# A change to a kernel

A Trainium2 kernel in raw Bass. Each change is traced through the code before it is run; then its result is given, and at the end why.

## The inputs

From the reference program:

~~~python
kernel_name = 'mk_hybrid_d1_jaxref_r8_07c625'
~~~

The reference program's inputs, by name, type and shape:

~~~text
L0_attn_a_x: float32 [16, 256, 128]
L0_attn_a_wq: float32 [128, 128]
L0_attn_a_wk: float32 [128, 128]
L0_attn_a_wv: float32 [128, 128]
L0_attn_b_w_q: float32 [16, 64, 128]
L0_attn_b_w_k: float32 [16, 64, 128]
L0_attn_b_w_v: float32 [16, 64, 128]
L0_attn_b_w_o: float32 [1024, 128]
L0_ffn_W1: float32 [8, 128, 512]
L0_ffn_b1: float32 [8, 512]
L0_ffn_W2: float32 [8, 512, 128]
L0_ffn_b2: float32 [8, 128]
L0_ffn_Wr: float32 [128, 8]
L0_ffn_br: float32 [8]
~~~

## The kernel

This version passes the check below. Parts that the changes do not touch are left out, as marked.

~~~python
from contextlib import ExitStack
import numpy as np
import concourse.bass as bass
from concourse import mybir
F32 = mybir.dt.float32
F32R = mybir.dt.float32r
BF16 = mybir.dt.bfloat16
I32 = mybir.dt.int32
ALU = mybir.AluOpType
ACT = mybir.ActivationFunctionType
AX = mybir.AxisListType
P = 128
NB, M, D = 16, 256, 128
TPB = M // P
NT = NB * TPB
H, DK = 16, 64
NPAIR = H // 2
E, F = 8, 512
FC = F // P
GROUPS = 2
GB = NB // GROUPS
GT = GB * TPB
NJ = GT + E - 1
NL = GROUPS * NJ
DI = D + 1
NONE = GT * P
W1W = F + FC
W2W = FC * D + D
RING = 4
EPS = 1e-5
SCALE_A = float(1.0 / np.sqrt(np.float32(D)))
SCALE_B = float(1.0 / np.sqrt(np.float32(DK)))
MASKED, HIGHEST = -3.0e38, 3.4e38
LENT = 20
XCHUNKS = ((0, 4), (4, NJ))
C_ID, C_UP, C_ONE = 0, P, 2 * P
C_ZERO, C_MASK = 3 * P, 4 * P
C_E8 = 5 * P
C_SCAN = C_E8 + E
C_TILE = C_SCAN + E * GT
C_W = C_TILE + NJ * E
def one_pass(ap):
    return ap.bitcast(F32R)
def ds(i, n=1):
    return bass.ds(i, n)
def fixed(v):
    return isinstance(v, int)
def wait(eng, sem, value):
    if not fixed(value) or value > 0:
        eng.wait_ge(sem, value)
def peeled(body, first, last, n=2):
    for s in range(first, last):
        body(s, s % n)
QUADS = NPAIR // 2
S_BANKS, T_BANK, QK_BANK, OUT_BANK, V_BANK = (0, 1, 2, 3), 4, 5, 6, 7
ONCE_BANK = S_BANKS[1]
def expert_steps(eng, step, first=0, beside=None):
    second, tail = NJ // RING * RING, NL // RING * RING
    peeled(step, first, 2 * RING, RING)
    peeled(step, 2 * RING, second, RING)
    peeled(step, second, second + RING, RING)
    peeled(step, second + RING, tail, RING)
    for s in range(tail, NL + 5):
        step(s, s % RING)
        if beside is not None and NL <= s < NL + 4:
            beside(s - NL)
def has(b, n=NB):
    return not fixed(b) or 0 <= b < n
def build(nc, ids, x, wqk_a, wv_a, rope, w_q, w_k, wv_b, w_o, W1, b1t, W2, b2, Wr, br, cst, out):
    ctx = ExitStack()
    with ctx:
        def sb(name, shape, dt=F32):
            return ctx.enter_context(nc.sbuf_tensor(name, shape, dt))
        def sem(name):
            return ctx.enter_context(nc.semaphore(name))
        xs_dram = [nc.dram_tensor(f"xs_dram{k}", [P * NJ, DI], F32, kind="Internal").ap() for k in range(4)]
        yt_dram = [nc.dram_tensor(f"yt_dram{k}", [NONE + P * NJ, D], F32, kind="Internal").ap() for k in range(4)]
        X = sb("X", [P, NT, D])
        idle = sb("idle", [P, 512], BF16)
        CST = sb("CST", [P, C_W])
        ident = CST[:, C_ID:C_ID + P]
        upperb = sb("upperb", [P, P], BF16)
        onesb = sb("onesb", [P, P], BF16)
        half = sb("half", [P, TPB])
        WQK = sb("WQK", [P, 4, D])
        WVA = sb("WVA", [P, D])
        ROPE = sb("ROPE", [P, 2, 2 * M])
        WQKh, WQKl = (sb(n, [P, 2, H * DK]) for n in ("WQKh", "WQKl"))
        WVBh, WVBl = (sb(n, [P, H * DK]) for n in ("WVBh", "WVBl"))
        WO = sb("WO", [P, NPAIR, D])
        W1S = sb("W1S", [P, E, W1W])
        W2S = sb("W2S", [P, E, W2W])
        WRS = sb("WRS", [P, E])
        BRS = sb("BRS", [P, E])
        LN = {}
# ... lines 96 to 103 left out
        TOK = sb("TOK", [P, NT, DI])
        XY = sb("XY", [P, NL, DI])
# ... lines 106 to 108 left out
        xnT = sb("xnT", [P, 2, M])
        rot = w1b1[:, :, 0:2 * M]
        qks = lent[:, 4 * TPB * M:4 * TPB * M + 2 * M]
        qk = sb("qk", [P, 2, 2, M])
        va = sb("va", [P, 2, TPB, D])
        nbF = sb("nbF", [P, 2, TPB])
        mxa, nba, rsa, ria = (sb(n, [P, 2, TPB]) for n in ("mxa", "nba", "rsa", "ria"))
        pa = lent[:, 0:2 * TPB * M].rearrange("p (a b m) -> p a b m", a=2, b=TPB)
        pTa = lent[:, 2 * TPB * M:4 * TPB * M].rearrange("p (a b m) -> p a b m", a=2, b=TPB)
        xh, xl = (sb(n, [P, 2, M]) for n in ("xh", "xl"))
        nbb, rsb, rib = (sb(n, [P, 4, TPB]) for n in ("nbb", "rsb", "rib"))
        pb = sb("pb", [P, 4, 3 * P])
        pT = sb("pT", [P, 4, 3 * P])
        vb = sb("vb", [P, 2, TPB, H * DK])
        yT = sb("yT", [P, 2, NPAIR, M])
        WQKB = yT[:, 0].rearrange("p a m -> p (a m)").rearrange("p (a c) -> p a c", a=2)
        WVB = pb.rearrange("p a b -> p (a b)")[:, 0:H * DK]
# ... lines 126 to 129 left out
        LG = sb("LG", [P, NT, E])
        GATE = sb("GATE", [P, NT])
        IDS = sb("IDS", [P, NT + NJ], I32)
        POS = sb("POS", [P, NT], I32)
        TE = sb("TE", [P, NL], I32)
# ... lines 135 to 156 left out
        PS = ctx.enter_context(nc.psum_tensor("PS", [P, 8, 512], F32))
        s_cst, s_x0, s_x1, s_wa, s_wb, s_wr, s_w1, s_w2, s_xs0 = (
            sem(n) for n in ("cst_in", "x_first_in", "x_rest_in", "w_attn_a_in", "w_attn_b_in", "w_router_in",
                             "w1_in", "w2_in", "xs_zeroed"))
        s_castb, s_zero, s_idle = sem("consts_cast"), sem("zeros_set"), sem("idle_set")
        (a_xT_ps, a_xT, a_qk_ps, a_qks, a_sin, a_rot, a_rope, a_v_ps, a_v, a_scores, a_max, a_nb, a_exp, a_rinv, a_pT_ps, a_pT,
         a_out_ps, a_x) = (sem("a_" + n) for n in (
             "xT_ps", "xT", "qk_ps", "qks", "sin", "rot", "rope", "v_ps", "v", "scores", "max", "nb", "exp", "rinv", "pT_ps", "pT",
             "out_ps", "x"))
        r_xT_ps, r_xT, r_lg_ps, r_lg = (sem("r_" + n) for n in ("xT_ps", "xT", "lg_ps", "lg"))
        s_nbF = sem("lnF_shift")
        r_step, r_exp, r_pre_ps = (sem("r_" + n) for n in ("step", "exp", "pre_ps"))
# ... lines 169 to 185 left out
        def _(sp):
            xv = x.rearrange("b (t p) d -> p (b t) d", p=P)
            sp.dma_start(CST[:, :], cst).then_inc(s_cst, 16)
            sp.dma_start(IDS[:, :], ids).then_inc(s_ids, 16)
            sp.dma_start(X[:, 0:4, :], xv[:, 0:4, :]).then_inc(s_x0, 16)
            sp.dma_start(WQK[:, :, :], wqk_a).then_inc(s_wa, 16)
            sp.dma_start(ROPE[:, :, :], rope).then_inc(s_wa, 16)
            sp.dma_start(WVA[:, :], wv_a).then_inc(s_wa, 16)
            sp.dma_start(WRS[:, :], Wr).then_inc(s_wr, 16)
            sp.dma_start(BRS[:, :], br.rearrange("(a e) -> a e", a=1).to_broadcast([P, E])).then_inc(s_wr, 16)
            sp.dma_start(X[:, 4:NT, :], xv[:, 4:NT, :]).then_inc(s_x1, 16)
            sp.wait_ge(s_zero, 3)
            for k in range(4):
                sp.dma_start(xs_dram[k].rearrange("(p j) d -> p j d", p=P), XY[:, 0:NJ, :]).then_inc(s_xs0, 16)
            sp.dma_start(W1S[:, :, 0:F], W1.rearrange("e d f -> d e f")).then_inc(s_w1, 16)
            sp.dma_start(W1S[:, :, F:W1W], b1t).then_inc(s_w1, 16)
            for c in range(FC):
                sp.dma_start(W2S[:, :, c * D:(c + 1) * D],
                             W2[:, c * P:(c + 1) * P, :].rearrange("e p d -> p e d")).then_inc(s_w2, 16)
            sp.dma_start(W2S[:, :, FC * D:W2W], b2.rearrange("(a e) d -> a e d", a=1).to_broadcast([P, E, D])
                         ).then_inc(s_w2, 16)
# ... lines 207 to 233 left out
        def _(pool):
# ... lines 235 to 263 left out
            def attn_a(s, u):
                if has(s - 4):
                    rstd(LN["F"], s - 4, u)
                if has(s):
                    rstd(LN["A"], s, u)
                b = s - 1
                if has(b):
                    pool.wait_ge(a_qks, b + 1)
                    wait(pool, a_rope, b)
                    if fixed(b) and b == 0:
                        pool.wait_ge(s_wa, 48)
                    nc.gpsimd.tensor_tensor(rot[:, 1, :], qks[:, :], ROPE[:, 1, :], ALU.mult).then_inc(a_sin, 1)
            peeled(attn_a, 0, 8)
            peeled(attn_a, 8, ROUTE0_AT - 1)
            attn_a(ROUTE0_AT - 1, 0)
# ... lines 279 to 286 left out
            for t in range(GT):
                pool.wait_ge(f_in, SCATTER_PACE[0][t])
                scatter(1, t)
            def attn_b(s, u, more=None):
# ... lines 291 to 326 left out
        def _(act):
            def router_copy(n, slot, bank):
                act.wait_ge(r_xT_ps, n + 1)
                wait(act, r_lg_ps, n - 1)
                nc.scalar.copy(fT[:, slot, :], PS[:, bank, 0:M]).then_inc(r_xT, 1)
            def attn_a(s, u, beside=None):
                v, late = (u + 1) % 2, s > NB
                def exp(b):
                    act.wait_ge(a_nb, b + 1)
                    wait(act, a_pT_ps, b - 1)
                    wait(act, a_rinv, b - 1)
                    for i in range(TPB):
                        last = nc.scalar.activation(pa[:, u, i, :], PS[:, 2, i * M:(i + 1) * M], ACT.Exp,
                                                    bias=nba[:, u, i:i + 1], scale=SCALE_A,
                                                    accum_out=rsa[:, u, i:i + 1])
                    last.then_inc(a_exp, 1)
                b = s - 1
                if has(b):
                    act.wait_ge(a_xT_ps, b + 1)
                    wait(act, a_v_ps, b - 1)
                    nc.scalar.copy(xnT[:, v, :], PS[:, 4, 0:M]).then_inc(a_xT, 1)
                if has(s - 5) and not late:
                    router_copy(s - 5, v, 7)
                b = s - 3
                if has(b):
                    act.wait_ge(a_pT_ps, b + 1)
                    wait(act, a_out_ps, b - 1)
                    nc.scalar.copy(pTa[:, v, :, :], PS[:, 3, :].rearrange("p (t m) -> p t m", t=TPB)).then_inc(a_pT, 1)
                b = s - 1
                if has(b):
                    act.wait_ge(a_qk_ps, b + 1)
                    wait(act, a_sin, b)
                    nc.scalar.copy(qks[:, :], PS[:, 1, :]).then_inc(a_qks, 1)
                if beside is not None:
                    beside()
                if has(s - 2) and late:
# ... lines 363 to 380 left out
                    exp(s - 2)
                b = s - 1
                if has(b):
                    act.wait_ge(a_v_ps, b + 1)
                    wait(act, a_out_ps, b - 1)
                    nc.scalar.copy(va[:, v, :, :], PS[:, 5, 0:TPB * D].rearrange("p (t d) -> p t d", t=TPB)).then_inc(a_v, 1)
            def route(k):
                act.wait_ge(r_step, STEPS * k + SHIFT_STEP)
                nc.scalar.activation(r_ex[:, :, :], r_sh[:, :, :], ACT.Exp).then_inc(r_exp, 1)
            def experts(layer):
                n0 = NL * layer
                def ring(j):
                    return n0 if fixed(j) and j < 2 else n0 + (j - 1)
                def step(s, u):
                    w, v = u % 2, (u + 1) % 2
                    j = s - 2
                    if has(j, NL):
                        act.wait_ge(f_xT_ps, n0 + (j + 1))
                        wait(act, f_h_ps, ring(j))
                        nc.scalar.copy(xsT[:, w, :], PS[:, 2 + w, 0:P]).then_inc(f_xT, 1)
                    j = s - 3
                    if has(j, NL):
                        act.wait_ge(f_h_ps, n0 + (j + 1))
                        wait(act, f_y_ps, ring(j))
                        for c in range(FC):
                            last = nc.scalar.activation(hT[:, v, c, :], PS[:, v, c * P:(c + 1) * P], ACT.Gelu,
                                                        bias=w1b1[:, v, F + c:F + c + 1])
                        last.then_inc(f_gelu, 1)
                route(GROUPS * layer + 1)
                expert_steps(act, step, 0, first_quarter if layer == 0 else None)
            def first_quarter(i):
                attn_b(0, 0, i, i + 1)
            def weight_parts(q):
                if q == 0:
                    act.wait_ge(s_wb, 64)
                c = slice(q % 2 * 512, q % 2 * 512 + 512)
                nc.scalar.copy(one_pass(WQKh[:, q // 2, c]), WQKB[:, q // 2, c]).then_inc(b_wh, 1)
            def attn_b(s, u, q0=0, q1=QUADS):
                hb, fb, gb, v = s - 1, s - 2, s - 3, (u + 1) % 2
                def exp(b, hh):
                    cnt = b * H + hh
                    act.wait_ge(b_nb, cnt + 1)
                    wait(act, b_pT_ps, cnt - 3)
                    wait(act, b_rinv, cnt - 3)
                    r, bank = hh % 4, S_BANKS[hh % 4]
                    nc.scalar.activation(pb[:, r, 0:P], PS[:, bank, 0:P], ACT.Exp, bias=nbb[:, r, 0:1],
                                         scale=-1.0, accum_out=rsb[:, r, 0:1])
                    nc.scalar.activation(pb[:, r, P:3 * P], PS[:, bank, P:3 * P], ACT.Exp,
                                         bias=nbb[:, r, 1:2], scale=-1.0,
                                         accum_out=rsb[:, r, 1:2]).then_inc(b_exp, 1)
# ... lines 431 to 469 left out
            for s in range(ROUTE0_AT - 1, NB + 5):
                attn_a(s, s % 2, (lambda: route(0)) if s == ROUTE0_AT else None)
            nc.scalar.copy(one_pass(WVBh[:, :]), WVB).then_inc(b_wh, 1)
            experts(0)
            peeled(attn_b, 1, 4)
# ... lines 475 to 481 left out
            experts(1)
        @block.vector
        def _(dve):
            nc.vector.memset(idle[:, :], 0.0).then_inc(s_idle, 1)
            dve.wait_ge(s_cst, 16)
            nc.vector.tensor_copy(upperb[:, :], CST[:, C_UP:C_UP + P])
            nc.vector.tensor_copy(onesb[:, :], CST[:, C_ONE:C_ONE + P])
            nc.vector.memset(half[:, :], -0.5).then_inc(s_castb, 1)
            def bn_stats(ln, n, tile, slot):
                dve.sem_inc(dve_waited)
                for i in range(TPB):
                    last = nc.vector.bn_stats(ln["stats"][:, slot, i, :], X[:, ds(tile + i), :])
                last.then_inc(ln["s_stats"], 1)
# ... lines 495 to 508 left out
            def norm_apply(ln, n, tile, slot):
                dve.wait_ge(ln["s_rstd"], n + 1)
                for i in range(TPB):
                    to = TOK[:, tile + i, 0:D] if ln is LN["F"] else ln["out"][:, slot, i, :]
                    last = nc.vector.tensor_scalar(to, X[:, ds(tile + i), :],
                                                   ln["mv"][:, slot, i, 0:1], ln["rstd"][:, slot, i:i + 1],
                                                   ALU.subtract, ALU.mult)
                last.then_inc(ln["s_out"], 1)
            def logits(n, tile, bank):
                dve.wait_ge(r_lg_ps, n + 1)
                nc.vector.tensor_tensor(LG[:, ds(tile, TPB), :],
                                        PS[:, bank, M:M + TPB * E].rearrange("p (t e) -> p t e", t=TPB),
                                        BRS[:, None, :].to_broadcast([P, TPB, E]), ALU.add).then_inc(r_lg, 1)
            def attn_a(s, u, parts=()):
                v, late = (u + 1) % 2, s > NB
                def part():
                    for _ in parts:
                        return
                def maximum(b):
                    dve.wait_ge(a_scores, b + 1)
                    wait(dve, a_exp, b - 1)
                    nc.vector.reduce_max(mxa[:, u, :], PS[:, 2, :].rearrange("p (t m) -> p t m", t=TPB),
                                         AX.X).then_inc(a_max, 1)
                def inverse(b):
                    dve.wait_ge(a_exp, b + 1)
                    nc.vector.reciprocal(ria[:, v, :], rsa[:, v, :]).then_inc(a_rinv, 1)
                def shift(b):
                    dve.wait_ge(a_max, b + 1)
                    nc.vector.tensor_scalar(nba[:, u, :], mxa[:, u, :], -SCALE_A, None, ALU.mult).then_inc(a_nb, 1)
                if fixed(s) and s == 0:
                    dve.wait_ge(s_x0, 16)
                if fixed(s) and s == 2:
                    dve.wait_ge(s_x1, 16)
                b = s - 4
                if has(b):
                    dve.wait_ge(a_out_ps, b + 1)
                    dve.wait_ge(a_rinv, b + 1)
                    for i in range(TPB):
                        last = nc.vector.scalar_tensor_tensor(
                            out=X[:, ds(TPB * b + i), :], in0=PS[:, 6, i * D:(i + 1) * D], scalar=ria[:, u, i:i + 1],
                            in1=X[:, ds(TPB * b + i), :], op0=ALU.mult, op1=ALU.add)
                    last.then_inc(a_x, 1)
                if has(s - 3) and not (late and s == NB + 2):
                    inverse(s - 3)
                f = s - 4
                if has(s):
                    bn_stats(LN["A"], s, TPB * s, u)
                if has(f):
                    dve.wait_ge(a_x, f + 1)
                    bn_stats(LN["F"], f, TPB * f, u)
                part()
                if has(f):
# ... lines 561 to 573 left out
                    norm_apply(LN["A"], s, TPB * s, u)
                b = s - 1
                if has(b):
                    dve.wait_ge(a_qk_ps, b + 1)
                    if fixed(b) and b == 0:
                        dve.wait_ge(s_wa, 48)
                    wait(dve, a_rope, b)
                    nc.vector.tensor_tensor(rot[:, 0, :], PS[:, 0, :], ROPE[:, 0, :], ALU.mult).then_inc(a_rot, 1)
                part()
                if late:
                    if has(s - 2):
                        maximum(s - 2)
                        shift(s - 2)
                    else:
                        weight_parts((0, 1, 3)[s - (NB + 2)])
                if has(f):
                    dve.wait_ge(LN["F"]["s_rstd"], f + 1)
                    nc.vector.scalar_tensor_tensor(out=nbF[:, u, :], in0=LN["F"]["mv"][:, u, :, 0], scalar=-1.0,
                                                   in1=LN["F"]["rstd"][:, u, :], op0=ALU.mult,
                                                   op1=ALU.mult).then_inc(s_nbF, 1)
                if late and s == NB + 2:
                    inverse(s - 3)
                part()
                if has(s - 2) and not late:
                    maximum(s - 2)
# ... lines 599 to 601 left out
                    if fixed(b) and b == 0:
                        dve.wait_ge(s_wr, 32)
                    logits(b, TPB * b, 7)
                if has(s - 2) and not late:
                    shift(s - 2)
                if s == NB + 3:
                    weight_parts(2)
                part()
                if has(s) and not (fixed(s) and s == 1):
                    if not fixed(s) or s >= 2:
                        dve.wait_ge(a_xT_ps, s - 1)
                    norm_apply(LN["A"], s, TPB * s, u)
                part()
                b = s - 1
                if has(b):
                    dve.wait_ge(a_rot, b + 1)
                    dve.wait_ge(a_sin, b + 1)
                    wait(dve, a_scores, b - 1)
                    nc.vector.tensor_tensor(qk[:, v, :, :].rearrange("p a m -> p (a m)"), rot[:, 0, :], rot[:, 1, :],
                                            ALU.add).then_inc(a_rope, 1)
                part()
            def route(k):
                g = k % GROUPS
                t0 = g * GT
                lg = LG[:, t0:t0 + GT, :]
                done = [STEPS * k]
                def then(ins):
                    done[0] += 1
                    ins.then_inc(r_step, 1)
                    yield
                    dve.wait_ge(r_step, done[0])
                def over_e(ap):
                    return ap.unsqueeze(2).to_broadcast([P, GT, E])
                dve.wait_ge(r_lg, GB * (k + 1))
                yield from then(nc.vector.reduce_max(r_mx[:, :], lg, AX.X))
                yield from then(nc.vector.tensor_tensor(r_sh[:, :, :], lg, over_e(r_mx[:, :]), ALU.subtract))
                yield from then(nc.vector.tensor_tensor(r_eq[:, :, :], lg, over_e(r_mx[:, :]), ALU.is_equal))
                e8 = CST[:, C_E8:C_E8 + E]
                yield from then(nc.vector.tensor_tensor(r_eq[:, :, :], r_eq[:, :, :], e8[:, None, :].to_broadcast([P, GT, E]),
                                             ALU.mult))
                yield from then(nc.vector.reduce_max(r_best[:, :], r_eq[:, :, :], AX.X))
                yield from then(nc.vector.tensor_tensor(r_hot[:, :, :].rearrange("p e t -> p t e"),
                                             e8[:, None, :].to_broadcast([P, GT, E]), over_e(r_best[:, :]),
                                             ALU.is_equal))
                dve.wait_ge(r_exp, k + 1)
                yield from then(nc.vector.reduce_sum(r_den[:, :], r_ex[:, :, :], AX.X))
                yield from then(nc.vector.reciprocal(GATE[:, t0:t0 + GT], r_den[:, :]))
                dve.wait_ge(r_pre_ps, k + 1)
                yield from then(nc.vector.tensor_copy(r_ps[:, :], PS[:, ROUTE_PLACES[k][0], ROUTE_PLACES[k][1]:ROUTE_PLACES[k][1] + 2 * E * GT]))
                assert done[0] == STEPS * k + READ_STEP
                pre = r_ps[:, 0:E * GT].rearrange("p (e t) -> p e t", e=E)
                tot = r_ps[:, E * GT:2 * E * GT]
                yield from then(nc.vector.tensor_tensor_scan(r_inc[:, :, :].rearrange("p e t -> p (e t)"),
                                                  CST[:, C_SCAN:C_SCAN + E * GT], tot, 0.0, ALU.mult, ALU.add))
                yield from then(nc.vector.tensor_tensor(r_exc[:, :, :].rearrange("p e t -> p (e t)"),
                                             r_inc[:, :, :].rearrange("p e t -> p (e t)"), tot, ALU.subtract))
                yield from then(nc.vector.tensor_scalar(r_cnt[:, :], r_inc[:, :, GT - 1], float(P - 1), None, ALU.add))
                yield from then(nc.vector.tensor_scalar(r_cnts[:, :], r_cnt[:, :], 7, None, ALU.logical_shift_right))
                yield from then(nc.vector.tensor_copy(r_nt[:, :], r_cnts[:, :]))
                yield from then(nc.vector.tensor_tensor_scan(r_cum[:, :], CST[:, C_ONE:C_ONE + E], r_nt[:, :], 0.0,
                                                  ALU.mult, ALU.add))
                yield from then(nc.vector.tensor_tensor(r_base[:, :], r_cum[:, :], r_nt[:, :], ALU.subtract))
                yield from then(nc.vector.scalar_tensor_tensor(
                    out=r_exc[:, :, :], in0=r_base[:, :].unsqueeze(2).to_broadcast([P, E, GT]), scalar=float(P),
                    in1=r_exc[:, :, :], op0=ALU.mult, op1=ALU.add))
                yield from then(nc.vector.tensor_tensor(r_exc[:, :, :], pre, r_exc[:, :, :], ALU.add))
                yield from then(nc.vector.tensor_tensor(r_exc[:, :, :], r_exc[:, :, :], r_hot[:, :, :], ALU.mult))
                yield from then(nc.vector.reduce_sum(r_pos[:, :], r_exc[:, :, :].rearrange("p e t -> p t e"), AX.X))
                yield from then(nc.vector.tensor_copy(r_posi[:, :], r_pos[:, :]))
                yield from then(nc.vector.tensor_scalar(r_tile[:, :], r_posi[:, :], 7, None, ALU.logical_shift_right))
                yield from then(nc.vector.tensor_copy(r_tilef[:, :], r_tile[:, :]))
                yield from then(nc.vector.tensor_scalar(r_pos[:, :], r_pos[:, :], float(NJ), None, ALU.mult))
                yield from then(nc.vector.scalar_tensor_tensor(out=POS[:, t0:t0 + GT], in0=r_tilef[:, :],
                                                    scalar=float(1 - NJ * P), in1=r_pos[:, :], op0=ALU.mult,
                                                    op1=ALU.add))
                yield from then(nc.vector.tensor_tensor(
                    r_cmp[:, :, :], CST[:, C_TILE:C_TILE + NJ * E].rearrange("p (j e) -> p j e", e=E),
                    r_cum[:, None, :].to_broadcast([P, NJ, E]), ALU.is_ge))
                yield from then(nc.vector.reduce_sum(r_te[:, :], r_cmp[:, :, :], AX.X))
                yield from then(nc.vector.tensor_scalar(TE[:, g * NJ:(g + 1) * NJ], r_te[:, :], float(E - 1), None, ALU.min))
                assert done[0] == STEPS * (k + 1), done[0]
            def experts(layer):
                n0 = NL * layer
                def ring(j):
                    return n0 if fixed(j) and j < 2 else n0 + (j - 1)
                def step(s, u):
                    v, w, r = (u + 1) % 2, u % 2, u % RING
                    if has(s - 2, NL):
                        e = dve.value_load(TE[0:1, ds(s - 2)], min_val=0, max_val=E - 1)
                    j = s - 5
                    if has(j, NL):
                        n = n0 + j
                        dve.wait_ge(f_y_ps, n + 1)
                        nc.vector.tensor_tensor(XY[:, ds(j), 0:D], PS[:, 6 + v, 0:D],
                                                w2b2[:, (u - 5) % RING, FC * D:W2W], ALU.add).then_inc(f_y, 1)
                    j = s - 2
                    if has(j, NL):
                        n = n0 + j
                        if fixed(j) and j == 0 and layer == 0:
                            dve.wait_ge(s_w1, 32)
                            dve.wait_ge(s_w2, 16 * (FC + 1))
                        wait(dve, f_h_ps, ring(j))
                        wait(dve, f_gelu, ring(j))
                        nc.vector.tensor_copy(w1b1[:, w, :], W1S[:, ds(e), :])
                        wait(dve, f_y, n0 if fixed(j) and j < RING else n0 + (j - (RING - 1)))
                        nc.vector.tensor_copy(w2b2[:, (u - 2) % RING, :], W2S[:, ds(e), :]).then_inc(f_w, 1)
                    j = s
                    if has(j, NL):
                        for kk in range(GROUPS):
                            for c, (j0, _) in enumerate(XCHUNKS):
                                if fixed(j) and j == (kk * NJ if kk else j0):
                                    dve.wait_ge(xs_in[GROUPS * layer + kk][c], 16)
                        wait(dve, f_xT_ps, ring(j))
                        nc.vector.tensor_copy(xs1[:, w, :], XY[:, ds(j), 0:D]).then_inc(f_in, 1)
                done = 0
                for i, _ in enumerate(route(GROUPS * layer + 1), 1):
                    if i in STEP_BEHIND[layer]:
                        step(done, done % RING)
                        done += 1
                expert_steps(dve, step, done, first_quarter if layer == 0 else None)
            def first_quarter(i):
                attn_b(0, 0, i, i + 1)
            def weight_parts(q):
                c = slice(q % 2 * 512, q % 2 * 512 + 512)
                dve.wait_ge(b_wh, q + 1)
                nc.vector.tensor_tensor(one_pass(WQKl[:, q // 2, c]), WQKB[:, q // 2, c], WQKh[:, q // 2, c],
                                        ALU.subtract).then_inc(b_wl, 1)
# ... lines 729 to 737 left out
                def maximum(b, hh):
                    dve.wait_ge(b_s_ps, b * NPAIR + (hh // 2 + 1))
                    dve.sem_inc(dve_waited)
                    for c0, c1, m in ((0, P, C_MASK), (P, 3 * P, C_ZERO)):
                        ps = PS[:, S_BANKS[hh % 4], c0:c1]
                        last = nc.vector.tensor_tensor_reduce(
                            ps, ps, CST[:, m:m + c1 - c0], -SCALE_B, HIGHEST, ALU.add, ALU.min,
                            nbb[:, hh % 4, c0 // P:c0 // P + 1])
                    last.then_inc(b_nb, 1)
                def reciprocal(b, hh):
                    cnt = b * H + hh
                    dve.wait_ge(b_exp, cnt + 1)
                    wait(dve, b_p, cnt - 3)
                    nc.vector.reciprocal(rib[:, hh % 4, :], rsb[:, hh % 4, :]).then_inc(b_rinv, 1)
# ... lines 752 to 755 left out
                def part(left):
                    left[0] -= 1
                    if left[0] >= 0:
                        for _ in parts:
                            return
# ... lines 761 to 860 left out
        def _(pe):
# ... lines 862 to 869 left out
            def router_T(n, bank):
                pe.wait_ge(LN["F"]["s_out"], n + 1)
                for i in range(TPB):
                    last = tr(PS[:, bank, i * P:(i + 1) * P], TOK[:, TPB * (n % NB) + i, 0:D], ident)
                last.then_inc(r_xT_ps, 1)
# ... lines 875 to 880 left out
            def attn_a(s, u, beside=None):
# ... lines 882 to 896 left out
                if has(b):
                    pe.wait_ge(a_exp, b + 1)
                    wait(pe, a_pT, b)
                    for kc in range(TPB):
                        for i in range(TPB):
                            last = tr(PS[:, 3, kc * M + i * P:kc * M + (i + 1) * P],
                                      pa[:, v, i, kc * P:(kc + 1) * P], ident)
                    last.then_inc(a_pT_ps, 1)
                b = s - 1
                if has(b):
                    if fixed(b) and b == 0:
                        pe.wait_ge(s_wa, 48)
                    pe.wait_ge(a_xT, b + 1)
                    wait(pe, a_rot, b)
                    wait(pe, a_qks, b)
                    for i in range(2):
                        for w in range(2):
                            last = mm(PS[:, i, w * M:(w + 1) * M], WQK[:, 2 * w + i, :], xnT[:, v, :],
                                      start=True, stop=True)
                    last.then_inc(a_qk_ps, 1)
                b = s - 2
                if has(b):
                    pe.wait_ge(a_rope, b + 1)
                    wait(pe, a_exp, b)
                    for i in range(TPB):
                        last = mm(PS[:, 2, i * M:(i + 1) * M], qk[:, u, 0, i * P:(i + 1) * P], qk[:, u, 1, :],
                                  start=True, stop=True)
                    last.then_inc(a_scores, 1)
                if has(s - 5) and not late:
                    router(s - 5, v, 7)
# ... lines 927 to 929 left out
                if has(b):
                    pe.wait_ge(a_pT, b + 1)
                    pe.wait_ge(a_v, b + 1)
                    wait(pe, a_x, b)
                    for i in range(TPB):
                        for kc in range(TPB):
                            last = mm(PS[:, 6, i * D:(i + 1) * D], pTa[:, v, kc, i * P:(i + 1) * P],
                                      va[:, v, kc, :], start=kc == 0, stop=kc == TPB - 1)
                    last.then_inc(a_out_ps, 1)
                b = s - 1
                if has(b):
                    wait(pe, a_v, b)
                    for i in range(TPB):
                        last = mm(PS[:, 5, i * D:(i + 1) * D], xnT[:, v, i * P:(i + 1) * P], WVA[:, :],
                                  start=True, stop=True)
                    last.then_inc(a_v_ps, 1)
                if late:
                    wait(pe, r_lg, s - 5)
                    router_T(s - 5, 7)
                    router(s - 5, v, 7)
            def route(k):
                bank, c0 = ROUTE_PLACES[k]
                pe.wait_ge(r_step, STEPS * k + HOT_STEP)
                hot = r_hot[:, :, :].rearrange("p e t -> p (e t)")
                mm(PS[:, bank, c0:c0 + E * GT], upperb[:, :], hot, start=True, stop=True)
                mm(PS[:, bank, c0 + E * GT:c0 + 2 * E * GT], onesb[:, :], hot, start=True,
                   stop=True).then_inc(r_pre_ps, 1)
            def experts(layer):
                n0 = NL * layer
# ... lines 959 to 996 left out
            def first_quarter(i):
                attn_b(0, 0, i, i + 1)
# ... lines 999 to 1125 left out
STEPS, SHIFT_STEP, HOT_STEP, READ_STEP = 28, 2, 6, 9
ROUTE2_AT = 11
ROUTE0_AT = 13
SCATTERS_A = (0, 0, 2, 2, 3, 3, 3, 3)
ROUTE_PLACES = ((4, M), (5, 0), (6, M), (5, 0))
STEP_BEHIND = ((22, 26, 28), (4, 8, 12, 16, 20, 24, 28))
SCATTER_PACE = (tuple(2 + t for t in range(GT)), tuple(7 + 3 * t // 4 for t in range(GT)))
_OUT = (NB, M, D)
def tables():
    i = np.arange(D // 2, dtype=np.float32)
    theta = np.power(np.float32(10000.0), (np.float32(-2.0) * (i - np.float32(1.0)) / np.float32(D)).astype(np.float32))
    ang = (np.arange(M, dtype=np.float32)[:, None] * theta[None, :].astype(np.float32)).astype(np.float32)
    cos, sin = np.cos(ang).T, np.sin(ang).T
    rope = np.zeros((P, 2, 2, M), np.float32)
    rope[0::2, 0], rope[1::2, 0] = cos[:, None, :], cos[:, None, :]
    rope[0::2, 1], rope[1::2, 1] = sin[:, None, :], -sin[:, None, :]
    cst = np.zeros((P, C_W), np.float32)
    r = np.arange(P)
    cst[:, C_ID:C_ID + P] = np.eye(P)
    cst[:, C_UP:C_UP + P] = r[:, None] < r[None, :]
    cst[:, C_ONE:C_ONE + P] = 1.0
    cst[:, C_ZERO:C_ZERO + P] = 0.0
    cst[:, C_MASK:C_MASK + P] = np.where(r[:, None] < r[None, :], MASKED, 0.0)
    cst[:, C_E8:C_E8 + E] = E - np.arange(E)
    cst[:, C_SCAN:C_SCAN + E * GT] = (np.arange(E * GT) % GT != 0)
    cst[:, C_TILE:C_TILE + NJ * E] = np.arange(NJ * E) // E
    return rope.reshape(P, 2, 2 * M), cst
def kernel(**inputs):
    import concourse.bacc as _bacc
    from concourse.bass_utils import run_bass_kernel_spmd as _run
    a = {n.replace("L0_", ""): np.asarray(v) for n, v in inputs.items()}
    swap = np.arange(D) ^ 1
    wq, wk = a["attn_a_wq"].T, a["attn_a_wk"].T
    rope, cst = tables()
    ids = np.concatenate([np.arange(NT)[None, :] % GT * P + np.arange(P)[:, None],
                          NONE + np.arange(P * NJ).reshape(P, NJ)], axis=1).astype(np.int32)
    arrays = {
        "ids": ids,
        "x": a["attn_a_x"],
        "wqk_a": np.stack([wq, wq[:, swap], wk, wk[:, swap]], axis=1),
        "wv_a": a["attn_a_wv"].T,
        "rope": rope,
        "w_q": a["attn_b_w_q"].reshape(H * DK, D).T,
        "w_k": a["attn_b_w_k"].reshape(H * DK, D).T,
        "wv_b": a["attn_b_w_v"].reshape(H * DK, D).T,
        "w_o": a["attn_b_w_o"],
        "W1": a["ffn_W1"],
        "b1t": a["ffn_b1"].reshape(E, FC, P).transpose(2, 0, 1),
        "W2": a["ffn_W2"],
        "b2": a["ffn_b2"],
        "Wr": a["ffn_Wr"],
        "br": a["ffn_br"],
        "cst": cst,
    }
    arrays = {f"in_{n}": np.ascontiguousarray(v) for n, v in arrays.items()}
    nc = _bacc.Bacc("TRN2", target_bir_lowering=False, num_devices=1)
    args = [nc.dram_tensor(n, v.shape, mybir.dt.from_np(v.dtype), kind="ExternalInput").ap()
            for n, v in arrays.items()]
    out = nc.dram_tensor("out_dram", _OUT, F32, kind="ExternalOutput").ap()
    build(nc, *args, out)
    r = _run(nc, [arrays], core_ids=[0])
    return r.results[0]["out_dram"]
~~~

## The check

Each version is built for the chip and then run in the instruction-level simulator with its race detector on. The run must end, and the outputs must be finite and agree with the reference within bounds. A version can fail by a data race, a semaphore race, a deadlock, NaN or inf, wrong values, a read of memory that it has not written, or a refusal by the build. The simulator fills memory that was never written with NaN and refuses most reads of bytes that still belong to an earlier tile.

## Change 1, to the kernel above

~~~diff
--- before.py
+++ after.py
@@ -28,7 +28,6 @@
 W2W = FC * D + D
 RING = 4
 EPS = 1e-5
-SCALE_A = float(1.0 / np.sqrt(np.float32(D)))
 SCALE_B = float(1.0 / np.sqrt(np.float32(DK)))
 MASKED, HIGHEST = -3.0e38, 3.4e38
 LENT = 20
@@ -54,6 +53,8 @@
 QUADS = NPAIR // 2
 S_BANKS, T_BANK, QK_BANK, OUT_BANK, V_BANK = (0, 1, 2, 3), 4, 5, 6, 7
 ONCE_BANK = S_BANKS[1]
+def by_halves(ap):
+    return ap.rearrange("p (t w h c) -> p t w h c", t=TPB, w=2, h=2)
 def expert_steps(eng, step, first=0, beside=None):
     second, tail = NJ // RING * RING, NL // RING * RING
     peeled(step, first, 2 * RING, RING)
@@ -66,7 +67,7 @@
             beside(s - NL)
 def has(b, n=NB):
     return not fixed(b) or 0 <= b < n
-def build(nc, ids, x, wqk_a, wv_a, rope, w_q, w_k, wv_b, w_o, W1, b1t, W2, b2, Wr, br, cst, out):
+def build(nc, ids, x, wqkv_a, rope, w_q, w_k, wv_b, w_o, W1, b1t, W2, b2, Wr, br, cst, out):
     ctx = ExitStack()
     with ctx:
         def sb(name, shape, dt=F32):
@@ -82,9 +83,8 @@
         upperb = sb("upperb", [P, P], BF16)
         onesb = sb("onesb", [P, P], BF16)
         half = sb("half", [P, TPB])
-        WQK = sb("WQK", [P, 4, D])
-        WVA = sb("WVA", [P, D])
-        ROPE = sb("ROPE", [P, 2, 2 * M])
+        WQKV = sb("WQKV", [P, 3 * D])
+        ROPE = sb("ROPE", [P, 3, TPB, D // 2])
         WQKh, WQKl = (sb(n, [P, 2, H * DK]) for n in ("WQKh", "WQKl"))
         WVBh, WVBl = (sb(n, [P, H * DK]) for n in ("WVBh", "WVBl"))
         WO = sb("WO", [P, NPAIR, D])
@@ -110,9 +110,10 @@
         rot = w1b1[:, :, 0:2 * M]
         qks = lent[:, 4 * TPB * M:4 * TPB * M + 2 * M]
         qk = sb("qk", [P, 2, 2, M])
-        va = sb("va", [P, 2, TPB, D])
+        qkn, qkT = qk[:, 0].rearrange("p a m -> p (a m)"), qk[:, 1]
+        va = sb("va", [P, 2, TPB, D + 1])
         nbF = sb("nbF", [P, 2, TPB])
-        mxa, nba, rsa, ria = (sb(n, [P, 2, TPB]) for n in ("mxa", "nba", "rsa", "ria"))
+        nba, ria = (sb(n, [P, 2, TPB]) for n in ("nba", "ria"))
         pa = lent[:, 0:2 * TPB * M].rearrange("p (a b m) -> p a b m", a=2, b=TPB)
         pTa = lent[:, 2 * TPB * M:4 * TPB * M].rearrange("p (a b m) -> p a b m", a=2, b=TPB)
         xh, xl = (sb(n, [P, 2, M]) for n in ("xh", "xl"))
@@ -159,10 +160,10 @@
             sem(n) for n in ("cst_in", "x_first_in", "x_rest_in", "w_attn_a_in", "w_attn_b_in", "w_router_in",
                              "w1_in", "w2_in", "xs_zeroed"))
         s_castb, s_zero, s_idle = sem("consts_cast"), sem("zeros_set"), sem("idle_set")
-        (a_xT_ps, a_xT, a_qk_ps, a_qks, a_sin, a_rot, a_rope, a_v_ps, a_v, a_scores, a_max, a_nb, a_exp, a_rinv, a_pT_ps, a_pT,
+        (a_xT_ps, a_xT, a_qkv_ps, a_qks, a_sin, a_rot, a_rope, a_qkT_ps, a_qkT, a_v, a_scores, a_nb, a_exp, a_rinv, a_pT_ps, a_pT,
          a_out_ps, a_x) = (sem("a_" + n) for n in (
-             "xT_ps", "xT", "qk_ps", "qks", "sin", "rot", "rope", "v_ps", "v", "scores", "max", "nb", "exp", "rinv", "pT_ps", "pT",
-             "out_ps", "x"))
+             "xT_ps", "xT", "qkv_ps", "qks", "sin", "rot", "rope", "qkT_ps", "qkT", "v", "scores", "nb", "exp", "rinv", "pT_ps",
+             "pT", "out_ps", "x"))
         r_xT_ps, r_xT, r_lg_ps, r_lg = (sem("r_" + n) for n in ("xT_ps", "xT", "lg_ps", "lg"))
         s_nbF = sem("lnF_shift")
         r_step, r_exp, r_pre_ps = (sem("r_" + n) for n in ("step", "exp", "pre_ps"))
@@ -188,9 +189,8 @@
             sp.dma_start(CST[:, :], cst).then_inc(s_cst, 16)
             sp.dma_start(IDS[:, :], ids).then_inc(s_ids, 16)
             sp.dma_start(X[:, 0:4, :], xv[:, 0:4, :]).then_inc(s_x0, 16)
-            sp.dma_start(WQK[:, :, :], wqk_a).then_inc(s_wa, 16)
-            sp.dma_start(ROPE[:, :, :], rope).then_inc(s_wa, 16)
-            sp.dma_start(WVA[:, :], wv_a).then_inc(s_wa, 16)
+            sp.dma_start(WQKV[:, :], wqkv_a).then_inc(s_wa, 16)
+            sp.dma_start(ROPE[:, :, :, :], rope).then_inc(s_wa, 16)
             sp.dma_start(WRS[:, :], Wr).then_inc(s_wr, 16)
             sp.dma_start(BRS[:, :], br.rearrange("(a e) -> a e", a=1).to_broadcast([P, E])).then_inc(s_wr, 16)
             sp.dma_start(X[:, 4:NT, :], xv[:, 4:NT, :]).then_inc(s_x1, 16)
@@ -271,8 +271,12 @@
                     pool.wait_ge(a_qks, b + 1)
                     wait(pool, a_rope, b)
                     if fixed(b) and b == 0:
-                        pool.wait_ge(s_wa, 48)
-                    nc.gpsimd.tensor_tensor(rot[:, 1, :], qks[:, :], ROPE[:, 1, :], ALU.mult).then_inc(a_sin, 1)
+                        pool.wait_ge(s_wa, 32)
+                    for h in range(2):
+                        last = nc.gpsimd.tensor_tensor(by_halves(rot[:, 1, :])[:, :, :, h, :],
+                                                       by_halves(qks)[:, :, :, 1 - h, :],
+                                                       ROPE[:, 1 + h, :, None, :].to_broadcast([P, TPB, 2, D // 2]), ALU.mult)
+                    last.then_inc(a_sin, 1)
             peeled(attn_a, 0, 8)
             peeled(attn_a, 8, ROUTE0_AT - 1)
             attn_a(ROUTE0_AT - 1, 0)
@@ -334,16 +338,14 @@
                 def exp(b):
                     act.wait_ge(a_nb, b + 1)
                     wait(act, a_pT_ps, b - 1)
-                    wait(act, a_rinv, b - 1)
                     for i in range(TPB):
                         last = nc.scalar.activation(pa[:, u, i, :], PS[:, 2, i * M:(i + 1) * M], ACT.Exp,
-                                                    bias=nba[:, u, i:i + 1], scale=SCALE_A,
-                                                    accum_out=rsa[:, u, i:i + 1])
+                                                    bias=nba[:, u, i:i + 1])
                     last.then_inc(a_exp, 1)
                 b = s - 1
                 if has(b):
                     act.wait_ge(a_xT_ps, b + 1)
-                    wait(act, a_v_ps, b - 1)
+                    wait(act, a_qkv_ps, b - 1)
                     nc.scalar.copy(xnT[:, v, :], PS[:, 4, 0:M]).then_inc(a_xT, 1)
                 if has(s - 5) and not late:
                     router_copy(s - 5, v, 7)
@@ -352,11 +354,16 @@
                     act.wait_ge(a_pT_ps, b + 1)
                     wait(act, a_out_ps, b - 1)
                     nc.scalar.copy(pTa[:, v, :, :], PS[:, 3, :].rearrange("p (t m) -> p t m", t=TPB)).then_inc(a_pT, 1)
+                b = s - 2
+                if has(b):
+                    act.wait_ge(a_qkT_ps, b + 1)
+                    wait(act, a_scores, b)
+                    nc.scalar.copy(qkT.rearrange("p w m -> p (w m)"), PS[:, 5, :]).then_inc(a_qkT, 1)
                 b = s - 1
                 if has(b):
-                    act.wait_ge(a_qk_ps, b + 1)
+                    act.wait_ge(a_qkv_ps, b + 1)
                     wait(act, a_sin, b)
-                    nc.scalar.copy(qks[:, :], PS[:, 1, :]).then_inc(a_qks, 1)
+                    nc.scalar.copy(qks.rearrange("p (t c) -> p t c", t=TPB), PS[:, 0:TPB, 0:2 * D]).then_inc(a_qks, 1)
                 if beside is not None:
                     beside()
                 if has(s - 2) and late:
@@ -381,9 +388,8 @@
                     exp(s - 2)
                 b = s - 1
                 if has(b):
-                    act.wait_ge(a_v_ps, b + 1)
                     wait(act, a_out_ps, b - 1)
-                    nc.scalar.copy(va[:, v, :, :], PS[:, 5, 0:TPB * D].rearrange("p (t d) -> p t d", t=TPB)).then_inc(a_v, 1)
+                    nc.scalar.copy(va[:, v, :, 0:D], PS[:, 0:TPB, 2 * D:3 * D]).then_inc(a_v, 1)
             def route(k):
                 act.wait_ge(r_step, STEPS * k + SHIFT_STEP)
                 nc.scalar.activation(r_ex[:, :, :], r_sh[:, :, :], ACT.Exp).then_inc(r_exp, 1)
@@ -482,6 +488,7 @@
             experts(1)
         @block.vector
         def _(dve):
+            nc.vector.memset(va[:, :, :, D:D + 1], 1.0)
             nc.vector.memset(idle[:, :], 0.0).then_inc(s_idle, 1)
             dve.wait_ge(s_cst, 16)
             nc.vector.tensor_copy(upperb[:, :], CST[:, C_UP:C_UP + P])
@@ -527,33 +534,26 @@
                 def maximum(b):
                     dve.wait_ge(a_scores, b + 1)
                     wait(dve, a_exp, b - 1)
-                    nc.vector.reduce_max(mxa[:, u, :], PS[:, 2, :].rearrange("p (t m) -> p t m", t=TPB),
-                                         AX.X).then_inc(a_max, 1)
-                def inverse(b):
-                    dve.wait_ge(a_exp, b + 1)
-                    nc.vector.reciprocal(ria[:, v, :], rsa[:, v, :]).then_inc(a_rinv, 1)
-                def shift(b):
-                    dve.wait_ge(a_max, b + 1)
-                    nc.vector.tensor_scalar(nba[:, u, :], mxa[:, u, :], -SCALE_A, None, ALU.mult).then_inc(a_nb, 1)
+                    nc.vector.reduce_max(nba[:, u, :], PS[:, 2, :].rearrange("p (t m) -> p t m", t=TPB),
+                                         AX.X, negate=True).then_inc(a_nb, 1)
                 if fixed(s) and s == 0:
                     dve.wait_ge(s_x0, 16)
                 if fixed(s) and s == 2:
                     dve.wait_ge(s_x1, 16)
-                b = s - 4
-                if has(b):
-                    dve.wait_ge(a_out_ps, b + 1)
-                    dve.wait_ge(a_rinv, b + 1)
-                    for i in range(TPB):
-                        last = nc.vector.scalar_tensor_tensor(
-                            out=X[:, ds(TPB * b + i), :], in0=PS[:, 6, i * D:(i + 1) * D], scalar=ria[:, u, i:i + 1],
-                            in1=X[:, ds(TPB * b + i), :], op0=ALU.mult, op1=ALU.add)
-                    last.then_inc(a_x, 1)
-                if has(s - 3) and not (late and s == NB + 2):
-                    inverse(s - 3)
                 f = s - 4
+                if has(f):
+                    dve.wait_ge(a_out_ps, f + 1)
+                    out_ps = PS[:, 6, 0:TPB * DI].rearrange("p (t d) -> p t d", t=TPB)
+                    nc.vector.reciprocal(ria[:, u, :], out_ps[:, :, D]).then_inc(a_rinv, 1)
                 if has(s):
                     bn_stats(LN["A"], s, TPB * s, u)
                 if has(f):
+                    dve.wait_ge(a_rinv, f + 1)
+                    for i in range(TPB):
+                        last = nc.vector.scalar_tensor_tensor(
+                            out=X[:, ds(TPB * f + i), :], in0=out_ps[:, i, 0:D], scalar=ria[:, u, i:i + 1],
+                            in1=X[:, ds(TPB * f + i), :], op0=ALU.mult, op1=ALU.add)
+                    last.then_inc(a_x, 1)
                     dve.wait_ge(a_x, f + 1)
                     bn_stats(LN["F"], f, TPB * f, u)
                 part()
@@ -574,16 +574,18 @@
                     norm_apply(LN["A"], s, TPB * s, u)
                 b = s - 1
                 if has(b):
-                    dve.wait_ge(a_qk_ps, b + 1)
+                    dve.wait_ge(a_qkv_ps, b + 1)
                     if fixed(b) and b == 0:
-                        dve.wait_ge(s_wa, 48)
+                        dve.wait_ge(s_wa, 32)
                     wait(dve, a_rope, b)
-                    nc.vector.tensor_tensor(rot[:, 0, :], PS[:, 0, :], ROPE[:, 0, :], ALU.mult).then_inc(a_rot, 1)
+                    nc.vector.tensor_tensor(rot[:, 0, :].rearrange("p (t g c) -> p t g c", t=TPB, g=4),
+                                            PS[:, 0:TPB, 0:2 * D].rearrange("p t (g c) -> p t g c", g=4),
+                                            ROPE[:, 0, :, None, :].to_broadcast([P, TPB, 4, D // 2]),
+                                            ALU.mult).then_inc(a_rot, 1)
                 part()
                 if late:
                     if has(s - 2):
                         maximum(s - 2)
-                        shift(s - 2)
                     else:
                         weight_parts((0, 1, 3)[s - (NB + 2)])
                 if has(f):
@@ -591,8 +593,6 @@
                     nc.vector.scalar_tensor_tensor(out=nbF[:, u, :], in0=LN["F"]["mv"][:, u, :, 0], scalar=-1.0,
                                                    in1=LN["F"]["rstd"][:, u, :], op0=ALU.mult,
                                                    op1=ALU.mult).then_inc(s_nbF, 1)
-                if late and s == NB + 2:
-                    inverse(s - 3)
                 part()
                 if has(s - 2) and not late:
                     maximum(s - 2)
@@ -602,8 +602,6 @@
                     if fixed(b) and b == 0:
                         dve.wait_ge(s_wr, 32)
                     logits(b, TPB * b, 7)
-                if has(s - 2) and not late:
-                    shift(s - 2)
                 if s == NB + 3:
                     weight_parts(2)
                 part()
@@ -616,9 +614,8 @@
                 if has(b):
                     dve.wait_ge(a_rot, b + 1)
                     dve.wait_ge(a_sin, b + 1)
-                    wait(dve, a_scores, b - 1)
-                    nc.vector.tensor_tensor(qk[:, v, :, :].rearrange("p a m -> p (a m)"), rot[:, 0, :], rot[:, 1, :],
-                                            ALU.add).then_inc(a_rope, 1)
+                    wait(dve, a_qkT_ps, b)
+                    nc.vector.tensor_tensor(qkn, rot[:, 0, :], rot[:, 1, :], ALU.add).then_inc(a_rope, 1)
                 part()
             def route(k):
                 g = k % GROUPS
@@ -902,24 +899,31 @@
                             last = tr(PS[:, 3, kc * M + i * P:kc * M + (i + 1) * P],
                                       pa[:, v, i, kc * P:(kc + 1) * P], ident)
                     last.then_inc(a_pT_ps, 1)
+                b = s - 2
+                if has(b):
+                    pe.wait_ge(a_rope, b + 1)
+                    wait(pe, a_qkT, b)
+                    for i in range(TPB):
+                        for w in range(2):
+                            last = tr(PS[:, 5, w * M + i * P:w * M + (i + 1) * P], qkn[:, (2 * i + w) * D:(2 * i + w + 1) * D],
+                                      ident)
+                    last.then_inc(a_qkT_ps, 1)
                 b = s - 1
                 if has(b):
                     if fixed(b) and b == 0:
-                        pe.wait_ge(s_wa, 48)
+                        pe.wait_ge(s_wa, 32)
                     pe.wait_ge(a_xT, b + 1)
                     wait(pe, a_rot, b)
-                    wait(pe, a_qks, b)
-                    for i in range(2):
-                        for w in range(2):
-                            last = mm(PS[:, i, w * M:(w + 1) * M], WQK[:, 2 * w + i, :], xnT[:, v, :],
-                                      start=True, stop=True)
-                    last.then_inc(a_qk_ps, 1)
+                    wait(pe, a_v, b)
+                    for i in range(TPB):
+                        last = mm(PS[:, i, 0:3 * D], xnT[:, v, i * P:(i + 1) * P], WQKV[:, :], start=True, stop=True)
+                    last.then_inc(a_qkv_ps, 1)
                 b = s - 2
                 if has(b):
-                    pe.wait_ge(a_rope, b + 1)
+                    pe.wait_ge(a_qkT, b + 1)
                     wait(pe, a_exp, b)
                     for i in range(TPB):
-                        last = mm(PS[:, 2, i * M:(i + 1) * M], qk[:, u, 0, i * P:(i + 1) * P], qk[:, u, 1, :],
+                        last = mm(PS[:, 2, i * M:(i + 1) * M], qkT[:, 0, i * P:(i + 1) * P], qkT[:, 1, :],
                                   start=True, stop=True)
                     last.then_inc(a_scores, 1)
                 if has(s - 5) and not late:
@@ -933,16 +937,9 @@
                     wait(pe, a_x, b)
                     for i in range(TPB):
                         for kc in range(TPB):
-                            last = mm(PS[:, 6, i * D:(i + 1) * D], pTa[:, v, kc, i * P:(i + 1) * P],
+                            last = mm(PS[:, 6, i * DI:(i + 1) * DI], pTa[:, v, kc, i * P:(i + 1) * P],
                                       va[:, v, kc, :], start=kc == 0, stop=kc == TPB - 1)
                     last.then_inc(a_out_ps, 1)
-                b = s - 1
-                if has(b):
-                    wait(pe, a_v, b)
-                    for i in range(TPB):
-                        last = mm(PS[:, 5, i * D:(i + 1) * D], xnT[:, v, i * P:(i + 1) * P], WVA[:, :],
-                                  start=True, stop=True)
-                    last.then_inc(a_v_ps, 1)
                 if late:
                     wait(pe, r_lg, s - 5)
                     router_T(s - 5, 7)
@@ -1135,10 +1132,9 @@
     i = np.arange(D // 2, dtype=np.float32)
     theta = np.power(np.float32(10000.0), (np.float32(-2.0) * (i - np.float32(1.0)) / np.float32(D)).astype(np.float32))
     ang = (np.arange(M, dtype=np.float32)[:, None] * theta[None, :].astype(np.float32)).astype(np.float32)
-    cos, sin = np.cos(ang).T, np.sin(ang).T
-    rope = np.zeros((P, 2, 2, M), np.float32)
-    rope[0::2, 0], rope[1::2, 0] = cos[:, None, :], cos[:, None, :]
-    rope[0::2, 1], rope[1::2, 1] = sin[:, None, :], -sin[:, None, :]
+    cos, sin = np.cos(ang), np.sin(ang)
+    rope = np.stack([cos, sin, -sin]) * np.float32(D) ** np.float32(-0.25)
+    rope = rope.reshape(3, TPB, P, D // 2).transpose(2, 0, 1, 3).astype(np.float32)
     cst = np.zeros((P, C_W), np.float32)
     r = np.arange(P)
     cst[:, C_ID:C_ID + P] = np.eye(P)
@@ -1149,21 +1145,19 @@
     cst[:, C_E8:C_E8 + E] = E - np.arange(E)
     cst[:, C_SCAN:C_SCAN + E * GT] = (np.arange(E * GT) % GT != 0)
     cst[:, C_TILE:C_TILE + NJ * E] = np.arange(NJ * E) // E
-    return rope.reshape(P, 2, 2 * M), cst
+    return rope, cst
 def kernel(**inputs):
     import concourse.bacc as _bacc
     from concourse.bass_utils import run_bass_kernel_spmd as _run
     a = {n.replace("L0_", ""): np.asarray(v) for n, v in inputs.items()}
-    swap = np.arange(D) ^ 1
-    wq, wk = a["attn_a_wq"].T, a["attn_a_wk"].T
+    halves = np.concatenate([np.arange(0, D, 2), np.arange(1, D, 2)])
     rope, cst = tables()
     ids = np.concatenate([np.arange(NT)[None, :] % GT * P + np.arange(P)[:, None],
                           NONE + np.arange(P * NJ).reshape(P, NJ)], axis=1).astype(np.int32)
     arrays = {
         "ids": ids,
         "x": a["attn_a_x"],
-        "wqk_a": np.stack([wq, wq[:, swap], wk, wk[:, swap]], axis=1),
-        "wv_a": a["attn_a_wv"].T,
+        "wqkv_a": np.concatenate([a["attn_a_wq"].T[:, halves], a["attn_a_wk"].T[:, halves], a["attn_a_wv"].T], axis=1),
         "rope": rope,
         "w_q": a["attn_b_w_q"].reshape(H * DK, D).T,
         "w_k": a["attn_b_w_k"].reshape(H * DK, D).T,
~~~

### Trace

1. The diff, hunk by hunk.
- `SCALE_A` is dropped, and `by_halves` views 512 columns as (t w h c) = 2·2·2·64.
- `WQK`, `WVA` and `ROPE[P,2,512]` become `WQKV[P,384]` and `ROPE[P,3,2,64]`.
- `qk` is split into `qkn` (slot 0) and `qkT` (slot 1). `va` gains a column. `mxa` and `rsa` go.
- Semaphores: `a_qk_ps`, `a_v_ps` and `a_max` go; `a_qkv_ps`, `a_qkT_ps` and `a_qkT` come.
- SP: two DMAs on `s_wa` instead of three.
- Pool: the sine product becomes two instructions.
- ACT: `exp` loses scale and accumulator. A `qkT` copy from bank 5 is added. `qks` and `va` come from banks 0 and 1.
- DVE: ones memset, negated maximum, reciprocal from bank 6, moved residual, `rot` from banks 0 and 1, `rope` into `qkn`.
- PE: transposes into bank 5, qkv into banks 0 and 1, scores from `qkT`, out 2×129 columns in bank 6.
- Host: tables and weights reordered.

2. Load counts. `WQKV` and `ROPE` each add 16, so the total is 32; Pool, DVE and PE wait `s_wa` 32 at b=0. No printed wait for 48 remains, and 32 is only reached when both loads have landed in full.

3. Projection shapes. `mm(PS[:, i, 0:3 * D], xnT[:, v, i*P:(i+1)*P], WQKV[:, :])` gives [128 tokens, 384], 1536 bytes of a 2048-byte bank, one bank per token tile. Columns 0:128 hold q (evens, then odds), 128:256 k, 256:384 v. `qks` takes 2·256 = 512 columns, its old size.

4. Are the rotary values the same? Old even channel: q_e·cos + q_o·sin; old odd channel: q_o·cos − q_e·sin. New h=0 reads half 1 times `ROPE[:,1]` = sin; h=1 reads half 0 times `ROPE[:,2]` = −sin. The cosine is broadcast over g=4. `reshape(3, TPB, P, D // 2).transpose(2, 0, 1, 3)` puts token t·128+p at [p, ., t, .]. q and k take the same channel permutation, so the dot product is unchanged. Each carries 128^-0.25, so the score carries 128^-0.5, the dropped `SCALE_A`. The exponent is then score − max with scale 1.

5. Operand forms. Pool operands are all SBUF, [P,2,2,64]. The DVE cosine product has one PSUM input with free dims (2,4,64). The Trainium skill's advanced page allows one instruction to read several PSUM banks. Three free dims fit the 3-D patterns of a tensor-tensor.

6. `qkn` has one copy. b=0: DVE writes it at s=1 and PE transposes at s=2 after `a_rope` ≥ 1. b=1: DVE's `wait(dve, a_qkT_ps, b)` needs 1, so the transposes of batch 0 are finished. b=15 needs 15. Bank 5: PE waits `a_qkT` ≥ b before overwriting. `qkT`: ACT waits `a_scores` ≥ b. All three single buffers are guarded.

7. Transpose indexing: slice (2i+w)·128 goes to bank 5 at w·256+i·128, so `qkT[:,0]` is q and `qkT[:,1]` is k over 256 tokens. The last slice ends at column 512. Scores read 128 query columns against 256 keys.

8. PE dropped `wait(pe, a_qks, b)` before rewriting banks 0 and 1. At s=5, qkv of b=4 follows a wait on `a_rope` ≥ 4 (batch 3) in the transpose block. `a_rope` of batch 3 needed `a_sin` 4, which needed `a_qks` 4. The DVE cosine read is covered by `a_rot` ≥ 4 and the value read by `a_v` ≥ 4. Every reader of batch 3 is therefore done.

9. `xnT` reuse: ACT waits `a_qkv_ps` ≥ b−1, the last reader of b−2 now that the separate v product is gone. The `va` copy lost its product wait, but `act.wait_ge(a_qkv_ps, b + 1)` sits ahead of the `qks` copy in the same step. Its slot waits `a_out_ps` ≥ b−1, covering batch b−2.

10. The ones column: the first DVE instruction writes it without an increment. PE's first read, at s=3, follows `a_rope` and hence far later DVE completions. VectorE's queue is strict FIFO in the Trainium skill's PSUM page, so those completions cover the memset. ACT writes only 0:D, disjoint bytes. No unwritten column remains.

11. Out in bank 6: two groups at 0:129 and 129:258. Each opens with start at kc=0 and closes at kc=1 before the next opens, so clearing the bank's bits loses no partial sum. Column 128 of each is the row sum, and `out_ps[:, :, D]` picks 128 and 257. The reciprocal waits `a_out_ps` f+1; the residual waits `a_rinv` f+1; PE waits `a_x` ≥ b before rewriting. Route 2 uses bank 6 from 256, two columns inside this range, but only in layer 1, after attention A.

12. Removed waits: `a_rinv` in `exp` guarded `rsa`, which is gone. `nba[:,u]` is rewritten only after `a_exp` ≥ b−1, so batch b−2 has been read. `negate=True` on the reduction is an option no page describes; it rests on the builder.

13. Can the new chain cycle? Step s=5. PE transposes need `a_rope` 4 (DVE at s=4), qkv needs `a_xT` 5 (ACT's first copy) and `a_v` 4 (ACT at s=4). ACT's `qkT` copy comes before its `qks` copy, matching PE's transposes before qkv. Scores then need `a_qkT` 4, already issued by ACT. DVE maximum needs scores, ACT exp needs `a_nb`, and `va` needs `a_out_ps` 3 (out of batch 2 at s=5), which needs `a_pT` 3, `a_v` 3 and `a_x` 2, all earlier. Drain, s=18: DVE's reciprocal needs `a_out_ps` 15, given by PE at s=17. No backward edge appears.

14. Are DVE's `rot` and ACT's `qks`/`va` unordered in banks 0 and 1? Yes: both wait `a_qkv_ps`, and formerly DVE had bank 0 and ACT banks 1 and 5. Both are reads, so no bytes conflict. The Trainium skill's PSUM page nevertheless says read against read in one bank and quadrant raises a collision on the chip. Whether the simulator's detector reports two reads cannot be settled from the code, so this stays open.

15. SBUF falls: weights from 2560 to 1536 bytes, rope from 4096 to 1536. `keep_clock`, `rstd` and the PE xT transposes are partly left out, so the bank `keep_clock` uses is not visible.

16. Weighing. Values, slots, counts and step order close. The riskiest new access is the paired DVE/ACT read of banks 0 and 1; its rewrite is closed by `wait(pe, a_rot, b)` and `wait(pe, a_v, b)`, but read against read remains a real risk of a bank conflict. Since no write is unordered, a pass is the likelier forecast.

Verdict before the run: it passes the check (chance of passing: 67 in 100).

### Result

The version failed with a data race.

~~~text
PsumBankConflict: PSUM bank conflict (core 0): DVE READ(PS) and the earlier Activation READ(PS) both use PSUM bank 0, partitions 0-31, and nothing orders them: the earlier instruction is Activation instruction #3 and engine DVE is only synchronized with Activation instructions through #1.
Prior Instruction I-1950 : ACT TensorCopy out=[dt.float32@va_set:[[516, 128], [129, 2], [1, 128]]] in=[dt.float32@PS_set+256:[[4096, 128], [512, 2], [1, 128]]]  update:S[a_v]++1
Current Instruction I-5323 : DVE TensorTensor wait:S[w_attn_a_in]>=32 out=[dt.float32@w1b1_set:[[1032, 128], [1, 512]]] in=[dt.float32@PS_set:[[4096, 128], [512, 2], [1, 256]], dt.float32@ROPE_set:[[384, 128], [64, 2], [0, 4], [1, 64]]] op=AluOpType.mult  update:S[a_rot]++1
~~~

## Trying a fix

Step 14 found it: the `va` copy (I-1950) and the cosine product (I-5323) share bank 0. DVE knows Activation only through #1, so the `qks` copy before `va` is equally unordered. One ACT wait on `a_rot` before `qks` covers both copies and both banks.

~~~diff
--- before.py
+++ after.py
@@ -363,4 +363,5 @@
                 if has(b):
                     act.wait_ge(a_qkv_ps, b + 1)
+                    act.wait_ge(a_rot, b + 1)
                     wait(act, a_sin, b)
                     nc.scalar.copy(qks.rearrange("p (t c) -> p t c", t=TPB), PS[:, 0:TPB, 0:2 * D]).then_inc(a_qks, 1)
~~~

ACT reads banks 0 and 1 only after the cosine product of the same batch, and PE still waits for `a_rot` and `a_v`. In the printed lines DVE needs nothing ahead of that product from ACT's work after `qks` in the same step; `maximum` and route 0's wait for `r_exp` likely fall behind it. The risks are a left-out DVE wait that closes a cycle, or a later conflict in a bank whose use is left out, so a pass is likely but not certain. Chance of passing: 77 in 100.

The patched version passed the check.

The run confirms that one ACT wait on `a_rot` removes the reported conflict and closes no cycle; the patched version was not run on a chip. It is a cure: both ACT reads now follow the DVE read of the same batch. It gives up the overlap of the `qks` copy with the cosine product, and Pool's sine product now starts after that product too. The forecast's placing of route 0's `r_exp` wait was a guess at left-out lines.

## Why change 1 failed

Two engines may not access one PSUM bank and quadrant at once, reads against reads included; the message and the Trainium skill's PSUM page both give this rule, and disjoint columns are no excuse. Before the change separate banks protected the lines: DVE read bank 0, ACT's `qks` copy bank 1 and its `va` copy bank 5.

A chip would be harmed if the reads overlap in time: that page measured ScalarE-read with VectorE-read raising the error, with mostly wrong data.

The trace in hindsight. Step 14 found the pair and cited the rule, then left it open: "Whether the simulator's detector reports two reads cannot be settled from the code". The check's text does not name a PSUM bank conflict, and the result counts it as a data race. Since the cited page includes reads against reads, the finding should have weighed for a failure. Step 14's "no bytes conflict" is true of bytes but does not answer a rule that goes by bank and quadrant. Step 16's "Since no write is unordered, a pass is the likelier forecast" is the false step: it used a write-only rule against that page.

The code showed it: one `a_qkv_ps` increment releases both engines onto banks 0 and 1.

Step 8 covers only PE's rewrite, not the readers among themselves.

To carry over. When a change packs results formerly in separate PSUM banks into one bank, list every access by engine, bank and quadrant, and require an order between any two engines that share a bank and quadrant, even where both only read disjoint columns.
